# A change to a kernel

A Trainium2 kernel in Tile for eight cores. Each change is traced through the code before it is run; then its result is given, and at the end why.

## The inputs

The reference program's inputs, by name, type and shape, before any split over the cores:

~~~text
L0_attn_a_x: bfloat16 [8, 512, 256]
L0_attn_a_Win: bfloat16 [256, 512]
L0_attn_a_bin_: bfloat16 [512]
L0_attn_a_Bp: bfloat16 [512, 16]
L0_attn_a_Cp: bfloat16 [16, 512]
L0_attn_a_Dp: bfloat16 [512]
L0_attn_a_Wout: bfloat16 [512, 256]
L0_attn_a_bout: bfloat16 [256]
L0_attn_b_Wqkv: bfloat16 [768, 256]
L0_attn_b_Wout: bfloat16 [256, 256]
L0_ffn_router_w: bfloat16 [16, 256]
L0_ffn_bias: bfloat16 [16]
L0_ffn_gate_w: bfloat16 [16, 256, 256]
L0_ffn_up_w: bfloat16 [16, 256, 256]
L0_ffn_down_w: bfloat16 [16, 256, 256]
L0_ffn_sh_gate_w: bfloat16 [256, 512]
L0_ffn_sh_up_w: bfloat16 [256, 512]
L0_ffn_sh_down_w: bfloat16 [512, 256]
~~~

## The kernel

This version passes the check below.

~~~python
import ml_dtypes
import numpy as np
import concourse.bass as bass
import concourse.tile as tile
from concourse import mybir
from concourse.kernels.custom_comms.mesh import tile_mesh_allgather_device
F32 = mybir.dt.float32
BF16 = mybir.dt.bfloat16
I32 = mybir.dt.int32
ACT = mybir.ActivationFunctionType
ALU = mybir.AluOpType
AX = mybir.AxisListType
P = 128
NBLK = 4
D = 256
E = 16
H = 16
CAP = 64
def input_shard_spec():
    return {"L0_attn_a_x": (("core_a", "core_b", "hbm"), None, None)}
def kernel(tc, ins, outs):
    nc = tc.nc
    out = outs[0]
    from contextlib import ExitStack
    with ExitStack() as es:
        const = es.enter_context(tc.sbuf_pool(name="const", bufs=1))
        wts = es.enter_context(tc.sbuf_pool(name="wts", bufs=1))
        act = es.enter_context(tc.sbuf_pool(name="act", bufs=1))
        work = es.enter_context(tc.sbuf_pool(name="work", bufs=4))
        small = es.enter_context(tc.sbuf_pool(name="small", bufs=2))
        sp = es.enter_context(tc.sbuf_pool(name="sp", bufs=2))
        psU = es.enter_context(tc.psum_pool(name="psU", bufs=4))
        psB = es.enter_context(tc.psum_pool(name="psB", bufs=1))
        psC = es.enter_context(tc.psum_pool(name="psC", bufs=2))
        i = np.arange(P)
        ex = i[None, :] - i[:, None]
        tabs = [np.eye(P), ex >= 0, ex > 0]
        for dlt in range(4):
            n = ex + P * dlt
            tabs.append(np.where(n >= 0, 0.9 ** np.maximum(n, 0).astype(np.float64), 0.0))
        cbf_np = np.concatenate([t.astype(np.float64) for t in tabs], axis=1).astype(ml_dtypes.bfloat16)
        par = (i // 16) % 2
        beat_np = np.where(np.arange(4)[None, :] < np.arange(4)[:, None], -1e-37, 0.0).reshape(1, 16).repeat(P, 0)
        cf_np = np.concatenate(
            [
                np.tile(np.arange(1, P + 1), (P, 1)),
                np.stack([(par == 0) * 0.25, (par == 1) * 0.25], 1),
                beat_np,
            ],
            axis=1,
        ).astype(np.float32)
        cbf_d = nc.inline_tensor(cbf_np, name="cbf_tab")
        cf_d = nc.inline_tensor(cf_np, name="cf_tab")
        x0 = act.tile([P, NBLK, D], BF16, name="x0")
        xsrc = ins["L0_attn_a_x"][0].rearrange("(b p) d -> p b d", p=P)
        nc.sync.dma_start(out=x0[:, 0:2], in_=xsrc[:, 0:2])
        nc.sync.dma_start(out=x0[:, 2:4], in_=xsrc[:, 2:4])
        cbf = const.tile([P, 7 * P], BF16, name="cbf")
        identt = const.tile([P, P], BF16, name="identt")
        nc.scalar.dma_start(out=identt[:], in_=cbf_d[:, 0:P])
        win = wts.tile([P, 2, 512], BF16, name="win")
        nc.scalar.dma_start(out=win[:], in_=ins["L0_attn_a_Win"][:, :].rearrange("(p k) f -> p k f", k=2))
        wouta = wts.tile([P, 4, D], BF16, name="wouta")
        nc.scalar.dma_start(out=wouta[:], in_=ins["L0_attn_a_Wout"][:, :].rearrange("(p k) f -> p k f", k=4))
        nc.scalar.dma_start(out=cbf[:, P:], in_=cbf_d[:, P:])
        cf = const.tile([P, cf_np.shape[1]], F32, name="cf")
        nc.scalar.dma_start(out=cf[:], in_=cf_d[:])
        ident = identt[:]
        tri = cbf[:, P : 2 * P]
        ustr = cbf[:, 2 * P : 3 * P]
        decay = cbf[:, 3 * P :].rearrange("p (d t) -> p d t", t=P)
        iota1 = cf[:, 0:P]
        pm = cf[:, P : P + 2]
        beat = cf[:, P + 2 : P + 18].rearrange("p (i j) -> p i j", i=4)
        mhalf_t = const.tile([P, 2], F32, name="mhalf_t")
        nc.vector.memset(mhalf_t[:], -0.5)
        mhalf = mhalf_t[:]
        onesrow = const.tile([1, P], BF16, name="onesrow")
        nc.vector.memset(onesrow[:], 1.0)
        onescol = const.tile([P, 1], BF16, name="onescol")
        nc.vector.memset(onescol[:], 1.0)
        cp = wts.tile([16, 512], BF16, name="cp")
        nc.gpsimd.dma_start(out=cp[:], in_=ins["L0_attn_a_Cp"][:, :])
        bp = wts.tile([P, 4, 16], BF16, name="bp")
        nc.gpsimd.dma_start(out=bp[:], in_=ins["L0_attn_a_Bp"][:, :].rearrange("(p k) j -> p k j", k=4))
        bin_ = wts.tile([P, 4], BF16, name="bin_")
        nc.gpsimd.dma_start(out=bin_[:], in_=ins["L0_attn_a_bin_"][:].rearrange("(p k) -> p k", k=4))
        dp = wts.tile([P, 4], BF16, name="dp")
        nc.gpsimd.dma_start(out=dp[:], in_=ins["L0_attn_a_Dp"][:].rearrange("(p k) -> p k", k=4))
        bout = wts.tile([1, D], BF16, name="bout")
        rw = wts.tile([E, D], BF16, name="rw")
        biasb = wts.tile([P, E], BF16, name="biasb")
        shg = wts.tile([P, 2, 512], BF16, name="shg")
        shu = wts.tile([P, 2, 512], BF16, name="shu")
        shd = wts.tile([P, 4, D], BF16, name="shd")
        wq = wts.tile([P, 6, D], BF16, name="wq")
        wo = wts.tile([P, 2, D], BF16, name="wo")
        nc.sync.dma_start(out=wq[:], in_=ins["L0_attn_b_Wqkv"][:, :].rearrange("(m p) d -> p m d", p=P))
        nc.sync.dma_start(out=shg[:], in_=ins["L0_ffn_sh_gate_w"][:, :].rearrange("(p k) f -> p k f", k=2))
        nc.sync.dma_start(out=shu[:], in_=ins["L0_ffn_sh_up_w"][:, :].rearrange("(p k) f -> p k f", k=2))
        nc.sync.dma_start(out=shd[:], in_=ins["L0_ffn_sh_down_w"][:, :].rearrange("(p k) f -> p k f", k=4))
        gw, uw, dw = [], [], []
        for j in range(E // 2):
            for lst, nm in ((gw, "gate"), (uw, "up"), (dw, "down")):
                w_ = wts.tile([P, 2, 2, D], BF16, name=f"{nm}{j}")
                nc.sync.dma_start(
                    out=w_[:], in_=ins[f"L0_ffn_{nm}_w"][2 * j : 2 * j + 2].rearrange("e (p k) f -> p e k f", k=2)
                )
                lst += [w_[:, 0], w_[:, 1]]
        nc.sync.dma_start(out=wo[:], in_=ins["L0_attn_b_Wout"][:, :].rearrange("(m p) d -> p m d", p=P))
        def transpose_to(dst, src_list):
            n = len(src_list)
            w = src_list[0].shape[0]
            pt = psC.tile([P, n * w], BF16, name="pt", tag="m")
            for i, s in enumerate(src_list):
                nc.tensor.transpose(pt[:, i * w : (i + 1) * w], s, ident[:w, :w])
            nc.scalar.copy(dst, pt[:])
        def ln_scale(xin, hf, keep=False):
            st = small.tile([P, 2, 6], F32, name="st")
            mv = small.tile([P, 2, 2], F32, name="mv")
            rs = small.tile([P, 2], F32, name="rs")
            for i in range(2):
                nc.vector.bn_stats(out=st[:, i], in_=xin[:, 2 * hf + i])
            for i in range(2):
                nc.vector.bn_aggr(out=mv[:, i], in_=st[:, i])
            nc.vector.tensor_scalar(out=rs[:], in0=mv[:, :, 1], scalar1=1e-5, scalar2=None, op0=ALU.add)
            nc.gpsimd.tensor_tensor(out=rs[:], in0=rs[:], in1=mhalf, op=ALU.pow)
            return mv, rs
        def ln_apply(xin, xnb, xnT, hf, mv, rs, split=True):
            for i in range(2):
                b = 2 * hf + i
                nc.vector.tensor_scalar(
                    out=xnb[:, b], in0=xin[:, b], scalar1=mv[:, i, 0:1], scalar2=rs[:, i : i + 1], op0=ALU.subtract, op1=ALU.mult
                )
            for i in range(2):
                b = 2 * hf + i
                pt = psC.tile([P, 2, P], BF16, name="pt", tag="m")
                for k in range(2):
                    nc.tensor.transpose(pt[:, k], xnb[:, b, k::2], ident)
                dst = xnT[:, :, b * P : (b + 1) * P]
                if i == 0 or not split:
                    nc.vector.tensor_copy(out=dst, in_=pt[:])
                else:
                    nc.scalar.copy(dst, pt[:])
        def layernorm_T(xin, xnb, xnT, hf):
            ln_apply(xin, xnb, xnT, hf, *ln_scale(xin, hf), split=False)
        def route(xnT, blocks, nm):
            nb = len(blocks)
            lg = psC.tile([P, nb, E], F32, name="lg", tag="m")
            for i, b in enumerate(blocks):
                for k in range(2):
                    nc.tensor.matmul(
                        lg[:, i], lhsT=xnT[:, k, b * P : (b + 1) * P], rhs=rwt[:, k], start=(i == 0 and k == 0), stop=(i == nb - 1 and k == 1)
                    )
            v = nc.vector
            t = lambda n, *s, dt=F32: small.tile([P, *s], dt, name=f"{n}_{nb}", bufs=1)
            ex = t("ex", nb, E)
            nc.scalar.activation(ex[:], lg[:], ACT.Exp, scale=-1.0)
            v.tensor_scalar(out=ex[:], in0=ex[:], scalar1=1.0, scalar2=None, op0=ALU.add)
            sc = t("sc", nb, E)
            v.reciprocal(sc[:], ex[:])
            s = t("s", 4 * nb, 6)
            bias4 = biasb[:].rearrange("p (g j) -> p g j", j=4).unsqueeze(1)
            v.tensor_tensor(
                out=s[:, :, 0:4].rearrange("p (b g) j -> p b g j", b=nb), in0=sc[:].rearrange("p b (g j) -> p b g j", j=4),
                in1=bias4.to_broadcast([P, nb, 4, 4]), op=ALU.add,
            )
            v.tensor_copy(out=s[:, :, 4:6], in_=s[:, :, 0:2])
            s4 = s[:, :, 0:4]
            pr = t("pr", 4 * nb, 2, 4)
            v.tensor_tensor(out=pr[:, :, 0], in0=s4, in1=s[:, :, 1:5], op=ALU.add)
            v.tensor_tensor(out=pr[:, :, 1], in0=s4, in1=s[:, :, 2:6], op=ALU.add)
            gs = t("gs", nb, 4)
            v.tensor_reduce(
                out=gs[:].rearrange("p b g -> p (b g)"), in_=pr[:].rearrange("p q a j -> p q (a j)"), axis=AX.X, op=ALU.max
            )
            df = t("df", nb, 4, 4)
            v.tensor_tensor(
                out=df[:], in0=gs[:].unsqueeze(2).to_broadcast([P, nb, 4, 4]),
                in1=gs[:].unsqueeze(3).to_broadcast([P, nb, 4, 4]), op=ALU.subtract,
            )
            v.tensor_tensor(out=df[:], in0=df[:], in1=beat.unsqueeze(1).to_broadcast([P, nb, 4, 4]), op=ALU.is_gt)
            rk = t("rk", 4 * nb)
            v.tensor_reduce(out=rk[:].rearrange("p (b g) -> p b g", b=nb), in_=df[:], axis=AX.X, op=ALU.add)
            gm = t("gm", 4 * nb, dt=I32)
            v.tensor_scalar(out=gm[:], in0=rk[:], scalar1=1.5, scalar2=None, op0=ALU.is_lt)
            mk = t("mk", nb, E)
            nc.gpsimd.memset(mk[:], -1.0)
            v.copy_predicated(
                mk[:].rearrange("p b (g j) -> p (b g) j", j=4), gm[:].unsqueeze(2).to_broadcast([P, 4 * nb, 4]), s4
            )
            m8 = t("m8", nb, 8)
            v8 = t("v8", nb, 8)
            nc.gpsimd.memset(v8[:], 3e38)
            for i in range(nb):
                v.max(out=m8[:, i], in_=mk[:, i])
            v.tensor_copy(out=v8[:, :, 0:4], in_=m8[:, :, 0:4])
            rp = t("rp", nb, 24)
            pad = t("pad", nb, 24)
            nc.gpsimd.memset(pad[:, :, E:], 3e38)
            v.tensor_copy(out=pad[:, :, 0:E], in_=mk[:])
            for i in range(nb):
                v.match_replace(out=rp[:, i], in_to_replace=v8[:, i], in_values=pad[:, i], imm_value=-3e38)
            sgb = t("sgb", nb, E, dt=BF16)
            v.tensor_tensor(out=sgb[:], in0=rp[:, :, 0:E], in1=mk[:], op=ALU.not_equal)
            pq = psC.tile([P, nb, E], F32, name="pq", tag="m")
            nc.tensor.matmul(pq[:].rearrange("p b e -> p (b e)"), lhsT=ustr, rhs=sgb[:].rearrange("p b e -> p (b e)"), start=True, stop=True)
            q = act.tile([P, nb, E], F32, name=f"q{nm}")
            v.scalar_tensor_tensor(out=q[:], in0=pq[:], scalar=1.0, in1=sgb[:], op0=ALU.add, op1=ALU.mult)
            tw = t("tw", nb, E)
            v.tensor_tensor(out=tw[:], in0=sgb[:], in1=sc[:], op=ALU.mult)
            den = t("den", nb, 1)
            v.tensor_reduce(out=den[:, :, 0], in_=tw[:], axis=AX.X, op=ALU.add)
            v.tensor_scalar(out=den[:], in0=den[:], scalar1=1e-20, scalar2=None, op0=ALU.add)
            rec = t("rec", nb, 1)
            v.reciprocal(rec[:], den[:])
            cw = act.tile([P, nb, E], F32, name=f"cw{nm}")
            v.scalar_tensor_tensor(out=cw[:], in0=tw[:], scalar=1.25, in1=rec[:].to_broadcast([P, nb, E]), op0=ALU.mult, op1=ALU.mult)
            return q, cw
        def dispatch(xnb, q, cw, rnd, hf):
            pmat = sp.tile([P, 2, E, CAP], BF16, name="pmat")
            pc = sp.tile([P, 2, E, CAP], BF16, name="pc")
            xg = sp.tile([P, 2, E, 2, CAP], BF16, name="xg")
            pct = sp.tile([P, 2, 8, P], BF16, name="pct")
            for g in range(2):
                es_ = slice(8 * g, 8 * g + 8)
                for i in range(2):
                    nc.vector.tensor_tensor(
                        out=pmat[:, i, es_], in0=iota1[:, rnd * CAP : (rnd + 1) * CAP].unsqueeze(1).to_broadcast([P, 8, CAP]),
                        in1=q[i][:, es_].unsqueeze(2).to_broadcast([P, 8, CAP]), op=ALU.is_equal,
                    )
                    nc.gpsimd.tensor_tensor(
                        out=pc[:, i, es_], in0=pmat[:, i, es_], in1=cw[i][:, es_].unsqueeze(2).to_broadcast([P, 8, CAP]), op=ALU.mult
                    )
                for i in range(2):
                    for k in range(2):
                        pg = psU.tile([P, 8, CAP], F32, name="pg", tag="up")
                        nc.tensor.matmul(
                            pg[:].rearrange("p e s -> p (e s)"), lhsT=xnb[:, 2 * hf + i, k::2],
                            rhs=pmat[:, i, es_].rearrange("p e s -> p (e s)"), start=True, stop=True,
                        )
                        dst = xg[:, k, es_, i]
                        if k == 0:
                            nc.scalar.copy(dst, pg[:])
                        else:
                            nc.vector.tensor_copy(out=dst, in_=pg[:])
            return pmat, pc, xg, pct
        def scatter_T(pc, pct, i):
            pt = psB.tile([P, 8, P], BF16, name="pt", tag="py")
            for j in range(8):
                nc.tensor.transpose(pt[:, j], pc[:, i, 2 * j : 2 * j + 2].rearrange("p e s -> p (e s)"), ident)
            nc.scalar.copy(pct[:, i], pt[:])
        def glu_tile(ps, hh, mode):
            g = ps[:, 0]
            sg_ = work.tile([P, D], BF16, name="sg_")
            if mode == "silu":
                nc.scalar.activation(sg_[:], g, ACT.Silu)
                nc.vector.scalar_tensor_tensor(out=hh, in0=sg_[:], scalar=2.0, in1=ps[:, 1], op0=ALU.mult, op1=ALU.mult)
                return
            th = work.tile([P, D], F32, name="th")
            nc.scalar.activation(th[:], g, ACT.Tanh, scale=0.5)
            if mode == "pool":
                gs_ = work.tile([P, D], BF16, name="gs_")
                nc.scalar.copy(gs_[:], g)
                nc.gpsimd.tensor_scalar(out=th[:], in0=th[:], scalar1=1.0, scalar2=None, op0=ALU.add)
                nc.gpsimd.tensor_tensor(out=sg_[:], in0=th[:], in1=gs_[:], op=ALU.mult)
            else:
                nc.vector.scalar_tensor_tensor(out=sg_[:], in0=th[:], scalar=1.0, in1=g, op0=ALU.add, op1=ALU.mult)
            nc.vector.tensor_tensor(out=hh, in0=sg_[:], in1=ps[:, 1], op=ALU.mult)
        def shared_up(xnT, hf, mode):
            tok = slice(hf * 256, hf * 256 + 256)
            hs = act.tile([P, 4, D], BF16, name="hsh", bufs=2)
            for f in range(4):
                ps = psU.tile([P, 2, D], F32, name="ps", tag="up")
                for w in range(2):
                    for k in range(2):
                        nc.tensor.matmul(
                            ps[:, w], lhsT=(shg, shu)[w][:, k, f::4], rhs=xnT[:, k, tok],
                            start=(w == 0 and k == 0), stop=(w == 1 and k == 1),
                        )
                glu_tile(ps, hs[:, f], mode)
            return hs
        def experts(xnb, q, cw, rnd, hf, hs, mode, finish):
            first = [True]
            pmat, pc, xg, pct = dispatch(xnb, q, cw, rnd, hf)
            yield
            if callable(hs):
                hs = hs()
            acc = psB.tile([P, 2, D], F32, name="acc", tag="acc")
            def add_to_acc(i, lhsT, rhs, last=False):
                nc.tensor.matmul(acc[:, i], lhsT=lhsT, rhs=rhs, start=first[0], stop=last)
                first[0] = False
            if hs is not None:
                for f in range(4):
                    for i in range(2):
                        add_to_acc(i, hs[:, f, i * P : (i + 1) * P], shd[:, f])
            hh_, ys = {}, {}
            def up(j):
                hh = work.tile([P, 2, 2, 2 * CAP], BF16, name="hh")
                for a in range(2):
                    e = 2 * j + a
                    ps = psU.tile([P, 2, 2, 2 * CAP], F32, name="ps", tag="up")
                    for w in range(2):
                        for f in range(2):
                            for k in range(2):
                                nc.tensor.matmul(
                                    ps[:, w, f], lhsT=(gw, uw)[w][e][:, k, f::2], rhs=xg[:, k, e].rearrange("p b s -> p (b s)"),
                                    start=(w == 0 and f == 0 and k == 0), stop=(w == 1 and f == 1 and k == 1),
                                )
                    glu_tile(ps[:].rearrange("p w f t -> p w (f t)"), hh[:, a].rearrange("p f t -> p (f t)"), mode)
                hh_[j] = hh
            def down(j):
                hh = hh_[j]
                py = psB.tile([P, 2, D], F32, name="py", tag="py")
                for i in range(2):
                    for f in range(2):
                        for a in range(2):
                            nc.tensor.matmul(
                                py[a * CAP : (a + 1) * CAP, i], lhsT=hh[:, a, f, i * CAP : (i + 1) * CAP], rhs=dw[2 * j + a][:, f],
                                start=(i == 0 and f == 0), stop=(i == 1 and f == 1),
                            )
                yy = work.tile([P, 2, D], BF16, name="yy")
                if j % 2 == 0:
                    nc.scalar.copy(yy[:], py[:])
                else:
                    nc.vector.tensor_copy(out=yy[:], in_=py[:])
                ys[j] = yy
            def comb(j):
                for i in range(2):
                    add_to_acc(i, pct[:, i, j], ys[j][:, i], last=(j == 7 and i == 1))
            up(0)
            yield
            up(1)
            scatter_T(pc, pct, 0)
            yield
            down(0)
            scatter_T(pc, pct, 1)
            for j in range(2, 10):
                if j < 8:
                    up(j)
                yield
                if j - 1 < 8:
                    down(j - 1)
                comb(j - 2)
                yield
            finish(acc)
        xnb0 = act.tile([P, NBLK, D], BF16, name="xnb0", tag="xnb", bufs=3)
        xnT0 = act.tile([P, 2, 512], BF16, name="xnT0", tag="xnT", bufs=3)
        xiT = act.tile([P, 4, 512], BF16, name="xiT", tag="xq")
        zz = act.tile([P, NBLK, D], BF16, name="zz", tag="zk")
        x1 = act.tile([P, NBLK, D], F32, name="x1", tag="xf", bufs=3)
        xnb1 = act.tile([P, NBLK, D], BF16, name="xnbm1", tag="xnb", bufs=3)
        xnT1 = act.tile([P, 2, 512], BF16, name="xnTm1", tag="xnT", bufs=3)
        cpt = wts.tile([P, 4, 16], BF16, name="cpt")
        gi = wts.tile([P, 4], F32, name="gi")
        wg = wts.tile([P, 4, D], BF16, name="wg")
        wd = wts.tile([P, 4, D], BF16, name="wd")
        rwt = wts.tile([P, 2, E], BF16, name="rwt")
        def inner(hf):
            tok = slice(hf * 256, hf * 256 + 256)
            for c2 in range(2):
                ps = psU.tile([P, 2, D], F32, name="ps", tag="up")
                for c in range(2):
                    for k in range(2):
                        nc.tensor.matmul(ps[:, c], lhsT=win[:, k, 2 * c2 + c :: 4], rhs=xnT0[:, k, tok], start=(c == 0 and k == 0), stop=(c == 1 and k == 1))
                for c in range(2):
                    cc = 2 * c2 + c
                    nc.scalar.activation(xiT[:, cc, tok], ps[:, c], ACT.Silu, bias=bin_[:, cc : cc + 1])
        def decay_in(hf):
            pz = psU.tile([P, 2, D], F32, name="pz", tag="up")
            for i in range(2):
                b = 2 * hf + i
                for c in range(4):
                    nc.tensor.matmul(pz[:, i], lhsT=xiT[:, c, b * P : (b + 1) * P], rhs=wg[:, c], start=(i == 0 and c == 0), stop=(i == 1 and c == 3))
            nc.vector.tensor_copy(out=zz[:, 2 * hf : 2 * hf + 2], in_=pz[:])
        def decay_out(hf):
            pa = psB.tile([P, 2, D], F32, name="acc", tag="acc")
            for i in range(2):
                b = 2 * hf + i
                for c in range(4):
                    nc.tensor.matmul(pa[:, i], lhsT=xiT[:, c, b * P : (b + 1) * P], rhs=wd[:, c], start=(i == 0 and c == 0), stop=False)
                nc.tensor.matmul(pa[:, i], lhsT=onesrow[:], rhs=bout[:], start=False, stop=False)
            for i in range(2):
                b = 2 * hf + i
                for kb in range(b + 1):
                    nc.tensor.matmul(pa[:, i], lhsT=decay[:, b - kb], rhs=zz[:, kb], start=False, stop=(i == 1 and kb == b))
            nc.vector.tensor_tensor(out=x1[:, 2 * hf : 2 * hf + 2], in0=pa[:], in1=x0[:, 2 * hf : 2 * hf + 2], op=ALU.add)
        vv = act.tile([P, NBLK, H, 17], BF16, name="vv")
        EN = mybir.EngineType
        startup = tc.manual_schedule(engines={EN.PE, EN.DVE, EN.Activation, EN.Pool})
        startup.__enter__()
        l0 = ln_scale(x0, 0)
        l1 = ln_scale(x0, 1)
        nc.gpsimd.dma_start(out=bout[:], in_=ins["L0_attn_a_bout"][:].rearrange("(o d) -> o d", o=1))
        nc.gpsimd.dma_start(out=rw[:], in_=ins["L0_ffn_router_w"][:, :])
        nc.gpsimd.dma_start(
            out=biasb[:], in_=ins["L0_ffn_bias"][:].rearrange("(o d) -> o d", o=1).to_broadcast([P, E])
        )
        nc.gpsimd.memset(vv[:, :, :, 16:17], 1.0)
        ln_apply(x0, xnb0, xnT0, 0, *l0)
        inner(0)
        ln_apply(x0, xnb0, xnT0, 1, *l1)
        transpose_to(cpt[:].rearrange("p k j -> p (k j)"), [cp[:, k::4] for k in range(4)])
        gp = small.tile([P, 4, 16], F32, name="gp")
        nc.vector.tensor_tensor(out=gp[:], in0=bp[:], in1=cpt[:], op=ALU.mult)
        nc.vector.tensor_reduce(out=gi[:], in_=gp[:], axis=AX.X, op=ALU.add)
        for k in range(4):
            nc.vector.tensor_scalar(out=wg[:, k], in0=wouta[:, k], scalar1=gi[:, k : k + 1], scalar2=None, op0=ALU.mult)
        for k in range(4):
            nc.vector.tensor_scalar(out=wd[:, k], in0=wouta[:, k], scalar1=dp[:, k : k + 1], scalar2=None, op0=ALU.mult)
        inner(1)
        decay_in(0)
        transpose_to(rwt[:].rearrange("p k e -> p (k e)"), [rw[:, k::2] for k in range(2)])
        decay_out(0)
        decay_in(1)
        l0 = ln_scale(x1, 0)
        decay_out(1)
        ln_apply(x1, xnb1, xnT1, 0, *l0)
        l1 = ln_scale(x1, 1)
        nc.vector.tensor_scalar(out=shd[:], in0=shd[:], scalar1=0.5, scalar2=None, op0=ALU.mult)
        ln_apply(x1, xnb1, xnT1, 1, *l1)
        startup.__exit__(None, None, None)
        q1, c1 = route(xnT1, (0, 1, 2, 3), "m1")
        hs10 = shared_up(xnT1, 0, "silu")
        x2 = act.tile([P, NBLK, D], F32, name="x2", tag="xf", bufs=3)
        wqT = wts.tile([P, 2, 768], BF16, name="wqT")
        woT = wts.tile([P, 2, D], BF16, name="woT")
        def attn_weights():
            for m in range(6):
                pt = psC.tile([P, 2, P], BF16, name="pt", tag="m")
                for k in range(2):
                    nc.tensor.transpose(pt[:, k], wq[:, m, k::2], ident)
                (nc.scalar.copy if m % 2 else nc.vector.tensor_copy)(out=wqT[:, :, m * P : (m + 1) * P], in_=pt[:])
            for m in range(2):
                pt = psC.tile([P, 2, P], BF16, name="pt", tag="m")
                for k in range(2):
                    nc.tensor.transpose(pt[:, k], wo[:, m, k * P : (k + 1) * P], ident)
                (nc.scalar.copy if m % 2 else nc.vector.tensor_copy)(out=woT[:, :, m * P : (m + 1) * P], in_=pt[:])
        xnbb = act.tile([P, NBLK, D], BF16, name="xnbb", tag="xnb", bufs=3)
        xnTb = act.tile([P, 2, 512], BF16, name="xnTb", tag="xnT", bufs=3)
        kT = act.tile([P, 2, 512], BF16, name="kT", tag="zk")
        qT = act.tile([P, 2, 2, 512], BF16, name="qT", tag="xq")
        x3 = act.tile([P, NBLK, D], F32, name="x3", tag="xf", bufs=3)
        def qkv(hf):
            layernorm_T(x2, xnbb, xnTb, hf)
            tok = slice(hf * 256, hf * 256 + 256)
            for m in range(2):
                pq = psC.tile([P, 2, D], F32, name="pq", tag="m")
                for w in range(2):
                    for k in range(2):
                        nc.tensor.matmul(
                            pq[:, w], lhsT=wqT[:, k, w * 256 + m * P : w * 256 + (m + 1) * P], rhs=xnTb[:, k, tok],
                            start=(w == 0 and k == 0), stop=(w == 1 and k == 1),
                        )
                for par in range(2):
                    nc.vector.tensor_scalar(out=qT[:, par, m, tok], in0=pq[:, 0], scalar1=pm[:, par : par + 1], scalar2=None, op0=ALU.mult)
                nc.vector.tensor_copy(out=kT[:, m, tok], in_=pq[:, 1])
            pv = psC.tile([P, 2, D], F32, name="pv", tag="m")
            for i in range(2):
                b = 2 * hf + i
                for k in range(2):
                    nc.tensor.matmul(
                        pv[:, i], lhsT=xnTb[:, k, b * P : (b + 1) * P], rhs=wqT[:, k, 512:768], start=(i == 0 and k == 0), stop=(i == 1 and k == 1)
                    )
            nc.vector.tensor_copy(
                out=vv[:, 2 * hf : 2 * hf + 2, :, 0:16], in_=pv[:].rearrange("p b (h d) -> p b h d", h=H)
            )
        po_of, left = {}, {}
        def att_tiles(hf):
            for qb in (2 * hf, 2 * hf + 1):
                nk = qb + 1
                n = 4 // nk if nk < 3 else 1
                rows = [[h for h in range(H) if (h % 8) // 2 == r] for r in range(4)]
                for rr in (0, 2):
                    for c in range(0, 4, n):
                        yield qb, nk, n, [rows[rr][c : c + n], rows[rr + 1][c : c + n]]
        def att_scores(qb, nk, n, banks):
            qs = slice(qb * P, (qb + 1) * P)
            ps = [psU.tile([P, 512], F32, name="ps", tag="up") for _ in range(2)]
            w = n * nk * P
            for c in range(n):
                for kb in range(nk):
                    for j in range(2):
                        h = banks[j][c]
                        m, r, pr_ = h // 8, (h % 8) // 2 * 32, h % 2
                        o = (c * nk + kb) * P
                        nc.tensor.matmul(
                            ps[j][:, o : o + P], lhsT=kT[r : r + 32, m, kb * P : (kb + 1) * P], rhs=qT[r : r + 32, pr_, m, qs],
                            start=(c == 0 and kb == 0), stop=(c == n - 1 and kb == nk - 1),
                        )
            out_ = []
            for j in range(2):
                pp = work.tile([P, 512], BF16, name="pp", bufs=10)
                nc.scalar.activation(pp[:, :w], ps[j][:, :w], ACT.Exp)
                p4 = pp[:, :w].rearrange("p (c k q) -> p c k q", c=n, k=nk)
                dg = p4[:, :, nk - 1]
                eng = nc.vector if n > 1 or j == 0 else nc.gpsimd
                eng.tensor_tensor(out=dg, in0=dg, in1=tri.unsqueeze(1).to_broadcast([P, n, P]), op=ALU.mult)
                out_.append(p4)
            return out_
        def att_av(qb, nk, n, banks, p4):
            if qb not in po_of:
                po_of[qb] = psC.tile([P, H, 17], F32, name="po", tag="m")
                left[qb] = H
            po = po_of[qb]
            for j in range(2):
                for c in range(n):
                    h = banks[j][c]
                    for kb in range(nk):
                        nc.tensor.matmul(
                            po[:, h], lhsT=p4[j][:, c, kb], rhs=vv[:, kb, h],
                            start=(left[qb] == H and kb == 0), stop=(left[qb] == 1 and kb == nk - 1),
                        )
                    left[qb] -= 1
            if left[qb]:
                return
            rc = small.tile([P, H, 1], F32, name="rc")
            nc.vector.reciprocal(rc[:], po[:, :, 16:17])
            on = work.tile([P, H, 16], BF16, name="on")
            nc.vector.tensor_tensor(out=on[:], in0=po[:, :, 0:16], in1=rc[:].to_broadcast([P, H, 16]), op=ALU.mult)
            onf = on[:].rearrange("p h d -> p (h d)")
            pt = psC.tile([P, 2, P], BF16, name="pt", tag="m")
            for k in range(2):
                nc.tensor.transpose(pt[:, k], onf[:, k * P : (k + 1) * P], ident)
            oT = work.tile([P, 2, P], BF16, name="oT")
            nc.vector.tensor_copy(out=oT[:], in_=pt[:])
            pr = psC.tile([P, D], F32, name="pr", tag="m")
            for k in range(2):
                nc.tensor.matmul(pr[:], lhsT=oT[:, k], rhs=woT[:, k], start=(k == 0), stop=(k == 1))
            nc.vector.tensor_tensor(out=x3[:, qb], in0=pr[:], in1=x2[:, qb], op=ALU.add)
        def attention(hf):
            qkv(hf)
            yield
            pend = []
            for job in att_tiles(hf):
                pend.append((*job, att_scores(*job)))
                yield
                if len(pend) > 3:
                    att_av(*pend.pop(0))
            while pend:
                att_av(*pend.pop(0))
                yield
        def run(gen, n=10**6):
            for _ in range(n):
                if next(gen, "end") == "end":
                    return
        def mix(ga, gb, na, nb):
            while True:
                for _ in range(na):
                    if next(ga, "end") == "end":
                        return
                run(gb, nb)
        def finish1(hf):
            def f(acc):
                nc.vector.tensor_tensor(out=x2[:, 2 * hf : 2 * hf + 2], in0=acc[:], in1=x1[:, 2 * hf : 2 * hf + 2], op=ALU.add)
            return f
        def finish2(hf):
            def f(acc):
                y = act.tile([P, 2, D], BF16, name=f"y{hf}")
                nc.vector.tensor_tensor(out=y[:], in0=acc[:], in1=x3[:, 2 * hf : 2 * hf + 2], op=ALU.add)
                every = act.tile([P, 8, 2 * D], BF16, name=f"every{hf}")
                tile_mesh_allgather_device(
                    tc, every[:], y[:].rearrange("p b d -> p (b d)"), "R p f -> S p R f", replica_groups=[list(range(8))], stream=hf
                )
                for r in range(8):
                    nc.sync.dma_start(
                        out=out[r, hf * 256 : hf * 256 + 256, :].rearrange("(b p) d -> p b d", p=P),
                        in_=every[:, r].rearrange("p (b d) -> p b d", b=2),
                    )
            return f
        def halves(t, hf=None):
            return [t[:, i] for i in range(2)] if hf is None else [t[:, 2 * hf + i] for i in range(2)]
        phase = tc.manual_schedule(engines={EN.Activation})
        hs11 = shared_up(xnT1, 1, "silu")
        phase.__enter__()
        e10 = experts(xnb1, halves(q1, 0), halves(c1, 0), 0, 0, hs10, "silu", finish1(0))
        run(e10, 8)
        attn_weights()
        run(e10)
        e11 = experts(xnb1, halves(q1, 1), halves(c1, 1), 0, 1, hs11, "silu", finish1(1))
        b0, b1 = attention(0), attention(1)
        run(e11, 9)
        run(b0, 1)
        run(e11)
        run(b0, 5)
        run(b1, 1)
        run(b0)
        xnb2 = act.tile([P, NBLK, D], BF16, name="xnbm2", tag="xnb", bufs=3)
        xnT2 = act.tile([P, 2, 512], BF16, name="xnTm2", tag="xnT", bufs=3)
        run(b1, 5)
        layernorm_T(x3, xnb2, xnT2, 0)
        run(b1, 4)
        q20, c20 = route(xnT2, (0, 1), "m20")
        run(b1, 7)
        e20 = experts(xnb2, halves(q20), halves(c20), 0, 0, lambda: shared_up(xnT2, 0, "silu"), "silu", finish2(0))
        run(e20, 1)
        run(b1)
        run(e20, 3)
        layernorm_T(x3, xnb2, xnT2, 1)
        run(e20, 2)
        q21, c21 = route(xnT2, (2, 3), "m21")
        run(e20, 4)
        e21 = experts(xnb2, halves(q21), halves(c21), 0, 1, lambda: shared_up(xnT2, 1, "silu"), "silu", finish2(1))
        run(e20, 6)
        run(e21, 1)
        run(e20)
        run(e21)
        phase.__exit__(None, None, None)
~~~

## The check

Each version is built for the chip and then run in the instruction-level simulator with its race detector on. The run must end, and the outputs must be finite and agree with the reference within bounds. A version can fail by a data race, a semaphore race, a deadlock, NaN or inf, wrong values, a read of memory that it has not written, or a refusal by the build. The simulator fills memory that was never written with NaN and refuses most reads of bytes that still belong to an earlier tile. Tile gives a tile its slot at its first write; tiles of one tag take their slots in the order in which the code first writes them, while other ready work may be reordered; a deadlock over slots is found when the kernel is built. The race detector takes semaphore waits and drains, with what follows from them, as order. Queue order serves between TensorE's matmuls and transposes, except in the row-tile case below; on another engine it does not order a compute instruction's write after an earlier compute instruction's read, whatever the distance. It also counts as data races, when nothing orders them, two engines on one PSUM bank and 32-partition quadrant, reads included; two matmuls from different row tiles of one tiling mode into one bank and quadrant; and two Pool instructions in which different Q7 cores both read or both write the same 16 partitions, the cores being counted from each operand's start partition. A wait on an engine's compute instruction covers its earlier compute instructions. Most reads of SBUF or PSUM bytes last written under another tensor's name are refused, padding included.

## Change 1, to the kernel above

~~~diff
--- before.py
+++ after.py
@@ -38,6 +38,7 @@
         for dlt in range(4):
             n = ex + P * dlt
             tabs.append(np.where(n >= 0, 0.9 ** np.maximum(n, 0).astype(np.float64), 0.0))
+        tabs.append((i[:, None] // 16 == np.arange(8)[None, :]).astype(np.float64))
         cbf_np = np.concatenate([t.astype(np.float64) for t in tabs], axis=1).astype(ml_dtypes.bfloat16)
         par = (i // 16) % 2
         beat_np = np.where(np.arange(4)[None, :] < np.arange(4)[:, None], -1e-37, 0.0).reshape(1, 16).repeat(P, 0)
@@ -55,7 +56,7 @@
         xsrc = ins["L0_attn_a_x"][0].rearrange("(b p) d -> p b d", p=P)
         nc.sync.dma_start(out=x0[:, 0:2], in_=xsrc[:, 0:2])
         nc.sync.dma_start(out=x0[:, 2:4], in_=xsrc[:, 2:4])
-        cbf = const.tile([P, 7 * P], BF16, name="cbf")
+        cbf = const.tile([P, 7 * P + 8], BF16, name="cbf")
         identt = const.tile([P, P], BF16, name="identt")
         nc.scalar.dma_start(out=identt[:], in_=cbf_d[:, 0:P])
         win = wts.tile([P, 2, 512], BF16, name="win")
@@ -68,7 +69,8 @@
         ident = identt[:]
         tri = cbf[:, P : 2 * P]
         ustr = cbf[:, 2 * P : 3 * P]
-        decay = cbf[:, 3 * P :].rearrange("p (d t) -> p d t", t=P)
+        decay = cbf[:, 3 * P : 7 * P].rearrange("p (d t) -> p d t", t=P)
+        headsel = cbf[:, 7 * P :]
         iota1 = cf[:, 0:P]
         pm = cf[:, P : P + 2]
         beat = cf[:, P + 2 : P + 18].rearrange("p (i j) -> p i j", i=4)
@@ -144,7 +146,7 @@
                     nc.scalar.copy(dst, pt[:])
         def layernorm_T(xin, xnb, xnT, hf):
             ln_apply(xin, xnb, xnT, hf, *ln_scale(xin, hf), split=False)
-        def route(xnT, blocks, nm):
+        def route(xnT, blocks, nm, mx, tiles=None):
             nb = len(blocks)
             lg = psC.tile([P, nb, E], F32, name="lg", tag="m")
             for i, b in enumerate(blocks):
@@ -205,7 +207,9 @@
             v.tensor_tensor(out=sgb[:], in0=rp[:, :, 0:E], in1=mk[:], op=ALU.not_equal)
             pq = psC.tile([P, nb, E], F32, name="pq", tag="m")
             nc.tensor.matmul(pq[:].rearrange("p b e -> p (b e)"), lhsT=ustr, rhs=sgb[:].rearrange("p b e -> p (b e)"), start=True, stop=True)
-            q = act.tile([P, nb, E], F32, name=f"q{nm}")
+            if tiles is None:
+                tiles = act.tile([P, nb, E], F32, name=f"q{nm}"), act.tile([P, nb, E], F32, name=f"cw{nm}")
+            q, cw = tiles
             v.scalar_tensor_tensor(out=q[:], in0=pq[:], scalar=1.0, in1=sgb[:], op0=ALU.add, op1=ALU.mult)
             tw = t("tw", nb, E)
             v.tensor_tensor(out=tw[:], in0=sgb[:], in1=sc[:], op=ALU.mult)
@@ -214,14 +218,24 @@
             v.tensor_scalar(out=den[:], in0=den[:], scalar1=1e-20, scalar2=None, op0=ALU.add)
             rec = t("rec", nb, 1)
             v.reciprocal(rec[:], den[:])
-            cw = act.tile([P, nb, E], F32, name=f"cw{nm}")
             v.scalar_tensor_tensor(out=cw[:], in0=tw[:], scalar=1.25, in1=rec[:].to_broadcast([P, nb, E]), op0=ALU.mult, op1=ALU.mult)
+            pn = psC.tile([1, nb * E], F32, name="pn", tag="m")
+            nc.tensor.matmul(pn[:], lhsT=onescol[:], rhs=sgb[:].rearrange("p b e -> p (b e)"), start=True, stop=True)
+            v.tensor_reduce(out=mx, in_=pn[:], axis=AX.X, op=ALU.max)
             return q, cw
-        def dispatch(xnb, q, cw, rnd, hf):
-            pmat = sp.tile([P, 2, E, CAP], BF16, name="pmat")
-            pc = sp.tile([P, 2, E, CAP], BF16, name="pc")
-            xg = sp.tile([P, 2, E, 2, CAP], BF16, name="xg")
-            pct = sp.tile([P, 2, 8, P], BF16, name="pct")
+        def load_flag(cnt, limit, nm):
+            top = small.tile([1, 1], F32, name="top" + nm)
+            nc.vector.tensor_reduce(out=top[:], in_=cnt, axis=AX.X, op=ALU.max)
+            flag = small.tile([1, 1], I32, name="flag" + nm)
+            nc.vector.tensor_scalar(out=flag[:], in0=top[:], scalar1=limit, scalar2=None, op0=ALU.is_gt)
+            return flag
+        def dispatch(xnb, q, cw, rnd, hf, tiles=None):
+            if tiles is None:
+                tiles = (
+                    sp.tile([P, 2, E, CAP], BF16, name="pmat"), sp.tile([P, 2, E, CAP], BF16, name="pc"),
+                    sp.tile([P, 2, E, 2, CAP], BF16, name="xg"), sp.tile([P, 2, 8, P], BF16, name="pct"),
+                )
+            pmat, pc, xg, pct = tiles
             for g in range(2):
                 es_ = slice(8 * g, 8 * g + 8)
                 for i in range(2):
@@ -244,7 +258,7 @@
                             nc.scalar.copy(dst, pg[:])
                         else:
                             nc.vector.tensor_copy(out=dst, in_=pg[:])
-            return pmat, pc, xg, pct
+            return tiles
         def scatter_T(pc, pct, i):
             pt = psB.tile([P, 8, P], BF16, name="pt", tag="py")
             for j in range(8):
@@ -280,13 +294,15 @@
                         )
                 glu_tile(ps, hs[:, f], mode)
             return hs
-        def experts(xnb, q, cw, rnd, hf, hs, mode, finish):
+        def experts(slots, hf, hs, mode, finish, extra=False):
             first = [True]
-            pmat, pc, xg, pct = dispatch(xnb, q, cw, rnd, hf)
-            yield
+            pmat, pc, xg, pct = slots
             if callable(hs):
                 hs = hs()
-            acc = psB.tile([P, 2, D], F32, name="acc", tag="acc")
+            if extra:
+                acc = psC.tile([P, 2, D], F32, name="acc2", tag="m")
+            else:
+                acc = psB.tile([P, 2, D], F32, name="acc", tag="acc")
             def add_to_acc(i, lhsT, rhs, last=False):
                 nc.tensor.matmul(acc[:, i], lhsT=lhsT, rhs=rhs, start=first[0], stop=last)
                 first[0] = False
@@ -386,6 +402,19 @@
                     nc.tensor.matmul(pa[:, i], lhsT=decay[:, b - kb], rhs=zz[:, kb], start=False, stop=(i == 1 and kb == b))
             nc.vector.tensor_tensor(out=x1[:, 2 * hf : 2 * hf + 2], in0=pa[:], in1=x0[:, 2 * hf : 2 * hf + 2], op=ALU.add)
         vv = act.tile([P, NBLK, H, 17], BF16, name="vv")
+        wqT = wts.tile([P, 2, 768], BF16, name="wqT")
+        woT = wts.tile([P, 2, D], BF16, name="woT")
+        def attn_weights():
+            for m in range(6):
+                pt = psC.tile([P, 2, P], BF16, name="pt", tag="m")
+                for k in range(2):
+                    nc.tensor.transpose(pt[:, k], wq[:, m, k::2], ident)
+                nc.scalar.copy(wqT[:, :, m * P : (m + 1) * P], pt[:])
+            for m in range(2):
+                pt = psC.tile([P, 2, P], BF16, name="pt", tag="m")
+                for k in range(2):
+                    nc.tensor.transpose(pt[:, k], wo[:, m, k * P : (k + 1) * P], ident)
+                nc.scalar.copy(woT[:, :, m * P : (m + 1) * P], pt[:])
         EN = mybir.EngineType
         startup = tc.manual_schedule(engines={EN.PE, EN.DVE, EN.Activation, EN.Pool})
         startup.__enter__()
@@ -419,28 +448,19 @@
         l1 = ln_scale(x1, 1)
         nc.vector.tensor_scalar(out=shd[:], in0=shd[:], scalar1=0.5, scalar2=None, op0=ALU.mult)
         ln_apply(x1, xnb1, xnT1, 1, *l1)
+        attn_weights()
         startup.__exit__(None, None, None)
-        q1, c1 = route(xnT1, (0, 1, 2, 3), "m1")
+        mx1 = act.tile([1, 1], F32, name="mx1")
+        mx2 = act.tile([1, 2], F32, name="mx2")
+        q1, c1 = route(xnT1, (0, 1, 2, 3), "m1", mx1[:])
         hs10 = shared_up(xnT1, 0, "silu")
         x2 = act.tile([P, NBLK, D], F32, name="x2", tag="xf", bufs=3)
-        wqT = wts.tile([P, 2, 768], BF16, name="wqT")
-        woT = wts.tile([P, 2, D], BF16, name="woT")
-        def attn_weights():
-            for m in range(6):
-                pt = psC.tile([P, 2, P], BF16, name="pt", tag="m")
-                for k in range(2):
-                    nc.tensor.transpose(pt[:, k], wq[:, m, k::2], ident)
-                (nc.scalar.copy if m % 2 else nc.vector.tensor_copy)(out=wqT[:, :, m * P : (m + 1) * P], in_=pt[:])
-            for m in range(2):
-                pt = psC.tile([P, 2, P], BF16, name="pt", tag="m")
-                for k in range(2):
-                    nc.tensor.transpose(pt[:, k], wo[:, m, k * P : (k + 1) * P], ident)
-                (nc.scalar.copy if m % 2 else nc.vector.tensor_copy)(out=woT[:, :, m * P : (m + 1) * P], in_=pt[:])
         xnbb = act.tile([P, NBLK, D], BF16, name="xnbb", tag="xnb", bufs=3)
         xnTb = act.tile([P, 2, 512], BF16, name="xnTb", tag="xnT", bufs=3)
         kT = act.tile([P, 2, 512], BF16, name="kT", tag="zk")
         qT = act.tile([P, 2, 2, 512], BF16, name="qT", tag="xq")
         x3 = act.tile([P, NBLK, D], F32, name="x3", tag="xf", bufs=3)
+        norms = act.tile([8, 2, 2, 2], F32, name="norms")
         def qkv(hf):
             layernorm_T(x2, xnbb, xnTb, hf)
             tok = slice(hf * 256, hf * 256 + 256)
@@ -455,6 +475,11 @@
                 for par in range(2):
                     nc.vector.tensor_scalar(out=qT[:, par, m, tok], in0=pq[:, 0], scalar1=pm[:, par : par + 1], scalar2=None, op0=ALU.mult)
                 nc.vector.tensor_copy(out=kT[:, m, tok], in_=pq[:, 1])
+                sq = work.tile([P, 2, D], BF16, name="sq", bufs=2)
+                nc.scalar.activation(sq[:], pq[:], ACT.Square)
+                pn = psU.tile([8, 2, D], F32, name="pn", tag="up")
+                nc.tensor.matmul(pn[:].rearrange("p w t -> p (w t)"), lhsT=headsel, rhs=sq[:].rearrange("p w t -> p (w t)"), start=True, stop=True)
+                nc.vector.tensor_reduce(out=norms[:, hf, m], in_=pn[:], axis=AX.X, op=ALU.max)
             pv = psC.tile([P, 2, D], F32, name="pv", tag="m")
             for i in range(2):
                 b = 2 * hf + i
@@ -465,6 +490,19 @@
             nc.vector.tensor_copy(
                 out=vv[:, 2 * hf : 2 * hf + 2, :, 0:16], in_=pv[:].rearrange("p b (h d) -> p b h d", h=H)
             )
+        def score_flag():
+            nm = small.tile([8, 2, 2], F32, name="nm")
+            nc.vector.tensor_tensor(out=nm[:], in0=norms[:, 0], in1=norms[:, 1], op=ALU.max)
+            bd = small.tile([8, 2], BF16, name="bd")
+            nc.vector.tensor_tensor(out=bd[:], in0=nm[:, :, 0], in1=nm[:, :, 1], op=ALU.mult)
+            bt = psC.tile([2, 8], BF16, name="bt", tag="m")
+            nc.tensor.transpose(bt[:], bd[:], ident[:8, :8])
+            br = small.tile([2, 1], BF16, name="br")
+            nc.vector.tensor_reduce(out=br[:], in_=bt[:], axis=AX.X, op=ALU.max)
+            bq = psC.tile([1, 2], BF16, name="bq", tag="m")
+            nc.tensor.transpose(bq[:], br[:], ident[:2, :2])
+            return load_flag(bq[:], SAFE, "s")
+        SAFE = (10.0 / 0.25) ** 2 * 0.9
         po_of, left = {}, {}
         def att_tiles(hf):
             for qb in (2 * hf, 2 * hf + 1):
@@ -512,8 +550,9 @@
                             start=(left[qb] == H and kb == 0), stop=(left[qb] == 1 and kb == nk - 1),
                         )
                     left[qb] -= 1
-            if left[qb]:
-                return
+            if left[qb] == 0:
+                att_out(qb, po)
+        def att_out(qb, po):
             rc = small.tile([P, H, 1], F32, name="rc")
             nc.vector.reciprocal(rc[:], po[:, :, 16:17])
             on = work.tile([P, H, 16], BF16, name="on")
@@ -528,6 +567,45 @@
             for k in range(2):
                 nc.tensor.matmul(pr[:], lhsT=oT[:, k], rhs=woT[:, k], start=(k == 0), stop=(k == 1))
             nc.vector.tensor_tensor(out=x3[:, qb], in0=pr[:], in1=x2[:, qb], op=ALU.add)
+        def attention_clipped():
+            for qb in range(NBLK):
+                nk = qb + 1
+                w = nk * P
+                qs = slice(qb * P, (qb + 1) * P)
+                po = psC.tile([P, H, 17], F32, name="po2", tag="m")
+                for h in range(H):
+                    m, r, pr_ = h // 8, (h % 8) // 2 * 32, h % 2
+                    ps = psU.tile([P, 512], F32, name="ps2", tag="up")
+                    nc.tensor.matmul(ps[:, :w], lhsT=qT[r : r + 32, pr_, m, qs], rhs=kT[r : r + 32, m, :w], start=True, stop=True)
+                    sc_ = work.tile([P, 512], F32, name="sc_", bufs=1)
+                    nc.vector.tensor_scalar(out=sc_[:, :w], in0=ps[:, :w], scalar1=-10.0, scalar2=10.0, op0=ALU.max, op1=ALU.min)
+                    dg = sc_[:, qb * P : w]
+                    nc.vector.scalar_tensor_tensor(out=dg, in0=ustr, scalar=-1e9, in1=dg, op0=ALU.mult, op1=ALU.add)
+                    top = small.tile([P, 1], F32, name="top")
+                    nc.vector.tensor_reduce(out=top[:], in_=sc_[:, :w], axis=AX.X, op=ALU.max, negate=True)
+                    pp = work.tile([P, 512], BF16, name="pp", bufs=10)
+                    nc.scalar.activation(pp[:, :w], sc_[:, :w], ACT.Exp, bias=top[:])
+                    pt = psB.tile([P, 4, P], BF16, name="ppt", tag="py")
+                    for kb in range(nk):
+                        nc.tensor.transpose(pt[:, kb], pp[:, kb * P : (kb + 1) * P], ident)
+                    pT = work.tile([P, 512], BF16, name="pp", bufs=10)
+                    nc.vector.tensor_copy(out=pT[:, :w], in_=pt[:, :nk].rearrange("p k q -> p (k q)"))
+                    for kb in range(nk):
+                        nc.tensor.matmul(
+                            po[:, h], lhsT=pT[:, kb * P : (kb + 1) * P], rhs=vv[:, kb, h],
+                            start=(h == 0 and kb == 0), stop=(h == H - 1 and kb == nk - 1),
+                        )
+                att_out(qb, po)
+        def overflow_fix(flag, jobs):
+            rv = nc.values_load(flag[0:1, 0:1], min_val=0, max_val=1)
+            with tc.If(rv > 0):
+                slots = None
+                for xs, xnb, q, cw, hf in jobs:
+                    slots = dispatch(xnb, q, cw, 1, hf, slots)
+                    def add(acc, xs=xs, hf=hf):
+                        rows = xs[:, 2 * hf : 2 * hf + 2]
+                        nc.vector.tensor_tensor(out=rows, in0=acc[:], in1=rows, op=ALU.add)
+                    run(experts(slots, hf, None, "silu", add, extra=True))
         def attention(hf):
             qkv(hf)
             yield
@@ -573,36 +651,49 @@
         phase = tc.manual_schedule(engines={EN.Activation})
         hs11 = shared_up(xnT1, 1, "silu")
         phase.__enter__()
-        e10 = experts(xnb1, halves(q1, 0), halves(c1, 0), 0, 0, hs10, "silu", finish1(0))
-        run(e10, 8)
-        attn_weights()
+        d10 = dispatch(xnb1, halves(q1, 0), halves(c1, 0), 0, 0)
+        flag1 = load_flag(mx1[:], CAP + 0.5, "1")
+        e10 = experts(d10, 0, hs10, "silu", finish1(0))
         run(e10)
-        e11 = experts(xnb1, halves(q1, 1), halves(c1, 1), 0, 1, hs11, "silu", finish1(1))
+        d11 = dispatch(xnb1, halves(q1, 1), halves(c1, 1), 0, 1)
+        overflow_fix(flag1, [(x2, xnb1, halves(q1, 0), halves(c1, 0), 0), (x1, xnb1, halves(q1, 1), halves(c1, 1), 1)])
+        e11 = experts(d11, 1, hs11, "silu", finish1(1))
         b0, b1 = attention(0), attention(1)
-        run(e11, 9)
+        run(e11, 8)
         run(b0, 1)
         run(e11)
         run(b0, 5)
         run(b1, 1)
         run(b0)
+        flag_s = score_flag()
         xnb2 = act.tile([P, NBLK, D], BF16, name="xnbm2", tag="xnb", bufs=3)
         xnT2 = act.tile([P, 2, 512], BF16, name="xnTm2", tag="xnT", bufs=3)
         run(b1, 5)
         layernorm_T(x3, xnb2, xnT2, 0)
         run(b1, 4)
-        q20, c20 = route(xnT2, (0, 1), "m20")
+        q20, c20 = route(xnT2, (0, 1), "m20", mx2[:, 0:1])
         run(b1, 7)
-        e20 = experts(xnb2, halves(q20), halves(c20), 0, 0, lambda: shared_up(xnT2, 0, "silu"), "silu", finish2(0))
-        run(e20, 1)
+        d20 = dispatch(xnb2, halves(q20), halves(c20), 0, 0)
         run(b1)
+        rv = nc.values_load(flag_s[0:1, 0:1], min_val=0, max_val=1)
+        with tc.If(rv > 0):
+            attention_clipped()
+            layernorm_T(x3, xnb2, xnT2, 0)
+            route(xnT2, (0, 1), "m20", mx2[:, 0:1], (q20, c20))
+            dispatch(xnb2, halves(q20), halves(c20), 0, 0, d20)
+        hs20 = shared_up(xnT2, 0, "silu")
+        e20 = experts(d20, 0, hs20, "silu", finish2(0))
         run(e20, 3)
         layernorm_T(x3, xnb2, xnT2, 1)
         run(e20, 2)
-        q21, c21 = route(xnT2, (2, 3), "m21")
+        q21, c21 = route(xnT2, (2, 3), "m21", mx2[:, 1:2])
+        flag2 = load_flag(mx2[:], CAP + 0.5, "2")
         run(e20, 4)
-        e21 = experts(xnb2, halves(q21), halves(c21), 0, 1, lambda: shared_up(xnT2, 1, "silu"), "silu", finish2(1))
+        hs21 = shared_up(xnT2, 1, "silu")
         run(e20, 6)
-        run(e21, 1)
+        d21 = dispatch(xnb2, halves(q21), halves(c21), 0, 1)
+        run(e20, 2)
+        overflow_fix(flag2, [(x3, xnb2, halves(q20), halves(c20), 0), (x3, xnb2, halves(q21), halves(c21), 1)])
         run(e20)
-        run(e21)
+        run(experts(d21, 1, hs21, "silu", finish2(1)))
         phase.__exit__(None, None, None)
~~~

### Trace

1. Hunks in order.
   - An eighth table (128×8 head selector) is added. `cbf` grows to 904 columns, `decay` is bounded and `headsel` is new.
   - `route` gains `mx` and `tiles`, plus `pn` in psC tag "m". `load_flag` is new.
   - `dispatch` can reuse tiles. `experts` takes `slots`, and `extra` puts `acc2` in psC.
   - `attn_weights` moves into startup, all its copies on ScalarE.
   - `qkv` adds `sq`, `pn` (psU) and `norms`. `score_flag`, `att_out`, `attention_clipped` and `overflow_fix` are new.
   - The schedule gains three `tc.If` blocks, and the `experts` generators yield once less.

2. Tables. Columns are 7·128+8 = 904. `cbf[:, P:]` loads 776 columns from `cbf_d[:, P:]`, also 776. `decay` is 3P..7P, four blocks, and `headsel` is 896..903, which that DMA writes. The tile and its source agree.

3. `route`'s count. `onescol` is written by `nc.vector.memset(onescol[:], 1.0)`. The matmul gives [1, nb·16], and the reduce into `mx1[:]` or `mx2[:, 0:1]` is [1,1]. psC has two slots; `lg`, `pq` and `pn` follow one another, and `b1`'s `po` may hold the other slot. `mx2` columns 0 and 1 are both written before `load_flag(mx2[:], ...)`. Reads follow writes.

4. Moved weights. `attn_weights` needs `wq`, `wo` and `ident`, all loaded by DMAs issued earlier. `wqT` and `woT` are created before use, and each psC `pt` is freed by its own copy. In startup's fixed order each transpose precedes its copy, so no cycle arises.

5. Norms. `sq` is [128,512] bf16; M = 8, N = 512 gives 2 KiB, one bank. The reduce gives [8,2] into `norms[:, hf, m]`. `pq` is read by DVE and by ScalarE; both reads are in one bank, and Tile serializes same-bank pairs of two engines, so no conflict stays unordered. Four trips (hf, m) fill `norms` before `score_flag()`, since `run(b1, 1)` precedes it.

6. `score_flag`. `bd` [8,2] transposes to `bt` [2,8], and `br` [2,1] to `bq` [1,2], both bf16 into bf16 PSUM. The Trainium skill says a 2-byte transpose writes pairs; counts 8 and 2 are even, so no half word is lost. `br` is a bf16 output of a max reduce: is that low-precision accumulation? A maximum of bf16 values rounds nothing. Whether the builder exempts max is not printed; some risk remains.

7. Yield counts. `experts` now yields 18 times: after up(0), after scatter 0, then twice for each j in 2..9. For `e20`: 3, 5, 9, 15, 17. So at `overflow_fix(flag2, ...)`, down(7) and comb(6) are done; comb(7) and `finish` remain. Still live are `acc` (psB), `ys[7]`, and d20's `pct`.

8. Would the third `pct` deadlock? Tag `pct` has 2 slots. d20, d21 and the fix each have a tile, and d20's is needed after the If. But a slot is taken at first write, and d21's `pct` is first written in `scatter_T` of `e21`, after the If. Inside the If, d20 holds at most one slot and the fix takes the other. When d21 writes, the fix and comb(7) are behind it. That closes `pct`.

9. The other tags there. d20's `pmat` and `pc` end with dispatch and scatter, and `xg` ends with up(7) before yield 13. So d21 holds one slot of each and the fix takes the second; `slots = dispatch(xnb, q, cw, 1, hf, slots)` reuses it for job two. `yy` has four slots, and Tile allocates from a free pool. `acc2` takes one psC slot; nothing else in `experts` uses psC. `py` is free because down(7)'s copy is issued. No `sp` slot inside the If needs a later release.

10. First fix. `e10` is finished, so x2 half 0 is written. d11 holds one `sp` set and the fix the other; x1 half 1 is updated before `finish1(1)` reads it. Round 1 uses `iota1` 64..127, values 65..128. The threshold 64.5 matches ranks over 64. The base passes with round 0 alone, which suggests but does not prove that no overflow occurs.

11. Clipped path. All of `b1` is done. `hs20` comes after the If, so psU is free there. Scores are [q, k]: lhsT = qT (K = 32), N up to 512, one bank. The mask `ustr` is 1 where column > row, so k > q gets −1e9. Successive heads in one psU slot are separated by DVE's read, so row tiles do not meet in a bank. `po2` has M = 128, K = 128. In `att_out`, `po2` is freed before `pt` and `pr` need both slots. x3, xnb2, q20, c20, mx2 and d20 are all rewritten in order, before `shared_up` reads xnT2. Values agree on either branch.

12. SBUF bytes per partition, padded to 32.
    - const 1824+256+608+32+256+32 = 3008.
    - wts 74176 (experts' weights 49152).
    - act 58592 (`every` 16384, `xf` 12288).
    - sp 2·20480 = 40960.
    - work: `sg_` 2048, `hh` 4096, `yy` 4096, `pp` 10240, `on` 2048, `oT` 2048, `sq` 2048, `sc_` 2048 = 28672. `th` and `gs_` are never reached, every mode being "silu".
    - small: route 3584 + 1824, the rest 1536 = 6944.

    The sum is 212352, against 208 KiB = 212992. It fits by 640 bytes. What the all-gather helper allocates is not printed.

13. PSUM: psU 4, psB 2 (`acc`, `py`), psC 2: eight banks. `ppt` shares tag `py`, `acc2` tag "m". No bank is added.

14. Flags: `load_flag` writes I32, and `values_load` reads `flag[0:1, 0:1]`, ordered by Tile. The limits of `values_load` under `manual_schedule` are not printed.

15. Weighing. No certain fault was found. The riskiest new access is the fix's `pct` write while d20's is live, closed by d21's `pct` being first written only in `e21`'s `scatter_T`. Residual risks are a build refusal (a few hundred bytes of room, the bf16 reduce) and a slot deadlock around the If blocks. The forecast is a pass.

Verdict before the run: it passes the check (chance of passing: 66 in 100).

### Result

The version passed the check.

## Why change 1 passed

A near version deadlocked:

~~~text
concourse.bass_interp.DeadlockException: Deadlock detected!
Tile pc_1012 (needed by I-1010, BassTileConditionalBlock from kernel.py::601) is waiting for a slot of tag 'pc' (without tag= or offset=, a tile's tag is its name) of pool 'sp' (bufs=2); only 1 of that tag's slots is held (by pc_961), but this control-flow block can't start until as many are free as its body uses.
If the tiles on a line above must be live at the same time, raise bufs= for their tag or give some of them another tag.
Core 0, ins I-1746, InstMatmult from kernel.py::322 deadlocked waiting for instruction I-1695, InstMatmult from kernel.py::322 to start in instruction I-1746
[cut]
~~~

From that version to this one:

~~~diff
--- before.py
+++ after.py
@@ -600,9 +600,11 @@
             rv = nc.values_load(flag[0:1, 0:1], min_val=0, max_val=1)
             with tc.If(rv > 0):
+                slots = None
                 for xs, xnb, q, cw, hf in jobs:
+                    slots = dispatch(xnb, q, cw, 1, hf, slots)
                     def add(acc, xs=xs, hf=hf):
                         rows = xs[:, 2 * hf : 2 * hf + 2]
                         nc.vector.tensor_tensor(out=rows, in0=acc[:], in1=rows, op=ALU.add)
-                    run(experts(dispatch(xnb, q, cw, 1, hf), hf, None, "silu", add, extra=True))
+                    run(experts(slots, hf, None, "silu", add, extra=True))
         def attention(hf):
             qkv(hf)
~~~

The easiest place to break was the slot count of pool `sp` (bufs=2) around the `tc.If` in `overflow_fix`. Before the first fix, `d11 = dispatch(...)` has written `pc` and `xg`, and `e11` reads them only after the block; `scatter_T` ends in `nc.scalar.copy`, which the Activation schedule keeps after it. One `pc` slot is therefore left.

In the near version each of two jobs called `dispatch(xnb, q, cw, 1, hf)` with no tiles, so the body made two `pc` tiles. Its message says one slot is held, by pc_961 (likely `d11`'s), and the block "can't start until as many are free as its body uses". The holder is released only after the block, so the build deadlocks.

The passing version sets `slots = None` and calls `slots = dispatch(xnb, q, cw, 1, hf, slots)`. Job one makes the tiles; job two rewrites them through `if tiles is None:`. The body needs one slot per `sp` tag, and one is free. Tile orders the rewrite after job one's reads. The deciding rule, that a conditional block reserves its slots before it starts, comes from the message. At the second fix the same count holds: `d21` keeps `pc` and `xg`.

On a chip. No chip run of this version is shown, and a pass in the simulator leaves that open.

The trace in hindsight. The forecast was right, and step 9 decided it: it quoted the reuse line and counted one held slot plus one for the fix. It did not state the rule of reserving slots before the block starts.

Step 10 is false in "d11 holds one `sp` set". `pct` is first written in `scatter_T`, after the block, and `pmat` is last read inside `dispatch`; `d11` keeps `pc` and `xg`. Step 9 makes the same slip in "d21 holds one slot of each": of the three tags it names, `d21` holds `pc` and `xg` across the block, but not `pmat`. Step 15 ranks `pct` as riskiest; the near version's message names `pc`.

The 17 yields, the 212352 bytes and the eight banks recount correctly. The pass settles the doubts on the bf16 max reduce, the helper's space and `values_load` under the schedule. Step 10's suggestion that no overflow occurs, which it did not claim to prove, remains a guess: the run does not show which arms executed.

To carry over. When a tile pool is used inside a conditional block, count per tag the slots held across it plus those its body uses against `bufs`; where a slot is held across the block, unrolled jobs that each create tiles can exceed it unless later jobs reuse the first one's, `bufs` is raised or some tiles get another tag.
